# A change to a kernel

A Trainium2 kernel in raw Bass. Each change is traced through the code before it is run; then its result is given, and at the end why.

## The inputs

From the reference program:

~~~python
kernel_name = 'mk_conv_preact_d2_conv_nhwc512_r2_6c1608'
~~~

The reference program's inputs, by name, type and shape:

~~~text
x: float32 [8, 32, 32, 256]
L0_conv_qkv_w: float32 [768, 256]
L0_conv_qkv_b: float32 [768]
L0_conv_bias_table: float32 [225, 16]
L1_conv_W: float32 [256, 256]
L1_conv_b: float32 [256]
~~~

## The kernel

This version passes the check below. Parts that the changes do not touch are left out, as marked.

~~~python
import concourse.bass as bass
from concourse import mybir
from contextlib import ExitStack
import itertools
def swin_attention_then_lif_kernel(nc, image, x, qkv_w, qkv_b, bias_table, lif_w, lif_b, out):
    f32, f32r = mybir.dt.float32, mybir.dt.float32r
    f16, bf16, i32 = mybir.dt.float16, mybir.dt.bfloat16, mybir.dt.int32
    ALU = mybir.AluOpType
    ACT = mybir.ActivationFunctionType
    AX = mybir.AxisListType
    SAMPLES, HEIGHT, WIDTH, C = image
    WIN = 8
    WS = WIN * WIN
    HEADS = bias_table.shape[1]
    D = C // HEADS
    HALVES = C // 128
    WROWS = HEIGHT // WIN
    WCOLS = WIDTH // WIN
    ROWS = SAMPLES * WROWS
    PAIRS = ROWS * 2
    ROWTOK = WCOLS * WS
    QUADS = 4
    QK_SCALE = float(D) ** -0.5
    TAU = 2.0
    EPS = 1e-5
    GROUP = C // 32
    MASK = -100.0
    OUTS = 3 * C + C
    PV_N = 2 * (D + 1)
    WIN_N = QUADS * PV_N
    ctx = ExitStack()
    with ctx:
        def sb(name, shape, dt):
            return ctx.enter_context(nc.sbuf_tensor(name, shape, dt))
        def sem(name):
            return ctx.enter_context(nc.semaphore(name))
        xc = sb("xc", [128, ROWS, HALVES * ROWTOK], f32)
        w_hi = sb("w_hi", [128, HALVES, 3 * C], f32r)
        w_lo = sb("w_lo", [128, HALVES, 3 * C], f32r)
        w_lif = sb("w_lif", [128, HALVES, C], f32)
        b_rows = sb("b_rows", [128, C], f32r)
        b_cols = sb("b_cols", [128, 3 * HALVES], f32)
# ... lines 43 to 53 stand in the diff
        neg_mean = sb("neg_mean", [128, (SAMPLES + 1) * HALVES], f32)
        rstd = sb("rstd", [128, (SAMPLES + 1) * HALVES], f32)
        shift = sb("shift", [128, (SAMPLES + 1) * HALVES], f32)
# ... lines 57 to 59 left out
        w_raw = sb("w_raw", [128, HALVES, OUTS], f32)
        bias_sum = w_raw[:, :, :].rearrange("p h (n j) -> p h n j", j=WS)
        bias_raw = sb("bias_raw", [128, WS * HEADS], f32)
        masks = sb("masks", [128, 4, WS], f32)
        bits = sb("bits", [128, 3], i32)
        flags = sb("flags", [128, 2], f32)
        xn = [sb(f"xn{i}", [128, HALVES * ROWTOK], f32) for i in range(2)]
        xn_hi = [sb(f"xn_hi{i}", [128, HALVES * ROWTOK], f32r) for i in range(2)]
        xn_lo = [sb(f"xn_lo{i}", [128, HALVES * ROWTOK], f32r) for i in range(2)]
# ... lines 69 to 77 stand in the diff
        p_hi = [sb(f"p_hi{i}", [128, 2 * QUADS, 2, WS], f16) for i in range(2)]
        p_lo = [sb(f"p_lo{i}", [128, 2 * QUADS, 2, WS], f16) for i in range(2)]
        neg_max = sb("neg_max", [128, 128], f16)
        max_rows = [sb(f"max_rows{i}", [128, 128], f16) for i in range(2)]
        b_raw = probs[:, :, :, :].rearrange("p g w i -> p (g w i)")[:, 0:C]
        recip = sb("recip", [128, HALVES, 2, 2 * QUADS], f32)
        attn = [sb(f"attn{i}", [128, HALVES, 2 * QUADS, D], f32) for i in range(2)]
        attn_cm = [sb(f"attn_cm{i}", [128, HALVES, 128], f32) for i in range(2)]
        unit = [sb(f"unit{i}", [128, HALVES * ROWTOK], f32) for i in range(4)]
        charged = [sb(f"charged{i}", [128, HALVES * ROWTOK], f32) for i in range(2)]
        first_charge = probs[:, :, :, :].rearrange("p g w i -> p (g w i)")[:, 0:HALVES * ROWTOK]
        membrane = sb("membrane", [128, HALVES * ROWTOK], f32)
        max_ps, score_ps, pv_ps, proj_ps = [
            ctx.enter_context(nc.psum_tensor(name, [128, 2, 512], f32))
            for name in ("max_ps", "score_ps", "pv_ps", "proj_ps")]
# ... lines 93 to 99 stand in the diff
        setup_act = sem("setup_act")
        setup_dve = sem("setup_dve")
        summed = sem("summed")
        bias_hi_done = sem("bias_hi_done")
        bias_q_done = sem("bias_q_done")
        bias_lo_done = sem("bias_lo_done")
# ... lines 106 to 120 left out
        k_ps_done = sem("k_ps_done")
        v_ps_done = sem("v_ps_done")
        q_flat_done = sem("q_flat_done")
# ... lines 124 to 132 stand in the diff
        max_ps_done = sem("max_ps_done")
        neg_max_done = sem("neg_max_done")
        max_turned = sem("max_turned")
        max_rows_done = sem("max_rows_done")
        score_ps_done = sem("score_ps_done")
        p_hi_done = sem("p_hi_done")
# ... lines 139 to 152 left out
        def wait(eng, s, value):
            if not isinstance(value, int) or value > 0:
                eng.wait_ge(s, value)
        def one(tensor, row):
            return tensor[:, bass.ds(row, 1), :].rearrange("p a n -> p (a n)")
        def run(eng, body):
# ... lines 159 to 166 stand in the diff
            return isinstance(n, int) and n < lag
        def norm_beside(s, k):
            if has_sample(s, 1):
                return s + 1, (s + 1) * HALVES, HALVES, k
            return SAMPLES, 0, EARLY, k - 3
        def norm_roots(eng, step_done, before, norm, first, width):
            cols = bass.ds(first, width)
            half, product, factor = (tiny[i][:, 0:width] for i in (3, 6, 7))
            roots = [root_guess[:, 0:width].bitcast(f32), tiny[4][:, 0:width], tiny[5][:, 0:width], rstd[:, cols]]
            eng.wait_ge(norm_dve, norm * NORM_STEPS + NORM_STEPS)
            for i in range(NEWTONS):
                done = before + 4 * i
                eng.tensor_tensor(product, roots[i], roots[i], ALU.mult).then_inc(step_done, 1)
                eng.wait_ge(step_done, done + 1)
                eng.tensor_tensor(factor, product, half, ALU.mult).then_inc(step_done, 1)
                eng.wait_ge(step_done, done + 2)
                eng.tensor_tensor(product, three_halves[:, 0:width], factor, ALU.subtract).then_inc(step_done, 1)
                eng.wait_ge(step_done, done + 3)
                eng.tensor_tensor(roots[i + 1], roots[i], product, ALU.mult).then_inc(step_done, 1)
                eng.wait_ge(step_done, done + 4)
            eng.tensor_tensor(shift[:, cols], neg_mean[:, cols], rstd[:, cols], ALU.mult).then_inc(norm_ready, 1)
        def is_last_pair(n):
            return isinstance(n, int) and n == PAIRS - 1
        def is_last_row(row, ahead=1):
# ... lines 191 to 193 left out
        def over_y(eng, body):
            for y in range(WROWS):
                body(y)
        BODY = 2 * WROWS
# ... lines 198 to 210 stand in the diff
        NORM_STEPS = 6
        ROOT_STEPS = 4 * NEWTONS
        def v_part(w, e):
            return proj_ps[w * WS:(w + 1) * WS, 0, :].rearrange("p (n e d) -> p n e d", e=2, d=D)[:, :, e, :]
        def v_block(buf, w, e):
            return buf[e * WS:(e + 1) * WS, :, :, w, e, 0:D].rearrange("p t n d -> p (t n) d")
        free_averages = proj_ps[:, 0, 0:2 * NORMS]
        spare_averages = pv_ps[:, 0, 512 - 2 * NORMS:512]
        block = ctx.enter_context(nc.Block())
        @block.sync
        def _(sp):
            for y in range(WROWS):
                sp.dma_start(xc[:, y, :], x[0, :, y, :]).then_inc(first_loaded[y], 16)
            sp.dma_start(w_raw[:, :, 0:3 * C], qkv_w.rearrange("(h p) n -> p h n", p=128)).then_inc(w_loaded, 16)
            span = 2 * WIN - 1
            for yj in range(WIN):
                src = bass.AP(tensor=bias_table.tensor, offset=yj * span * HEADS,
                              ap=[[HEADS, WIN], [span * HEADS, WIN], [1, WIN * HEADS]])
                for part in range(2):
                    rows = slice(part * WS + yj * WIN, part * WS + (yj + 1) * WIN)
                    sp.dma_start(bias_raw[rows, :], src).then_inc(tab_loaded, 16)
# ... lines 232 to 270 stand in the diff
                    sp.wait_ge(x_loaded, row * 16 + (WROWS if k == 0 else WROWS + 1) * 16)
                    for y in ((0, 1) if k == 0 else (k // 2 + 1,)):
                        sp.dma_start(one(xc, row + (2 * WROWS + y - k // 2)), x[bass.ds(s + 2, 1), :, y, :].rearrange("s p n -> (s p) n"))\
# ... lines 274 to 276 left out
            run(sp, pair)
            def store_units(y):
                for t in range(SAMPLES):
                    sp.wait_ge(spike_done, y * SAMPLES + (t + 1))
                    sp.dma_start(out[t, :, bass.ds(y, 1), :].rearrange("p y n -> p (y n)"), one(xc, y + t * WROWS))\
                      .then_inc(stored, 16)
            over_y(sp, store_units)
            sp.wait_ge(stored, 16 * ROWS)
        @block.gpsimd
        def _(pool):
            pool.memset(ident[:, :], 0.0).then_inc(const_step, 1)
# ... lines 288 to 290 left out
            pool.affine_select(out=ident[:, :], in_=ident[:, :], compare_op=ALU.not_equal, fill=1.0, base=0,
# ... lines 292 to 302 left out
            pool.memset(neg_max[:, :], 0.0).then_inc(const_step, 1)
            def ones_of_values(buf):
                for e in range(2):
                    for t in range(2):
                        last = pool.memset(buf[e * WS:(e + 1) * WS, t, :, :, e, D:D + 1], 1.0)
# ... lines 308 to 311 left out
            def low_part(slot, done):
                pool.wait_ge(xn_hi_done, done)
                pool.tensor_tensor(xn_lo[slot][:, :], xn[slot][:, :], xn_hi[slot][:, :].bitcast(f32), ALU.subtract)\
# ... lines 315 to 321 left out
            pool.wait_ge(xn_lo_done, 2)
            for buf in v_hi[1:]:
                last = ones_of_values(buf)
# ... lines 325 to 334 stand in the diff
            pool.wait_ge(bias_lo_done, 2)
            def add_attention(m, row, p):
                pool.wait_ge(attn_kept, m + 1)
                tokens = one(xc, row).rearrange("p (h n) -> p h n", h=HALVES)[:, :, p * 128:(p + 1) * 128]
                pool.tensor_tensor(tokens, tokens, attn_cm[p][:, :, :], ALU.add).then_inc(x1_done, 1)
            def pair(n, row, k, s):
                p = k % 2
                norm, first, width, stage = norm_beside(s, k)
                if p == 0 and not is_last_row(row, 2):
                    low_part(k // 2 % 2, row + 3)
                if stage == 2 and has_sample(s, 1):
                    norm_roots(pool, root_pool, (norm - 1) * ROOT_STEPS, norm, first, width)
                wait(pool, pv_ps_done, n - 1)
                for h in range(HALVES):
                    pool.wait_ge(p_hi_done, n * 2 + (h + 1))
                    quads = slice(h * QUADS, (h + 1) * QUADS)
                    pool.tensor_tensor(p_lo[p][:, quads, :, :].rearrange("p g w i -> p (g w i)"),
                                       probs[:, quads, :, :].rearrange("p g w i -> p (g w i)"),
                                       p_hi[p][:, quads, :, :].rearrange("p g w i -> p (g w i)"), ALU.subtract)\
# ... lines 354 to 356 left out
                if stage == 1 and not has_sample(s, 1):
                    norm_roots(pool, root_pool, (norm - 1) * ROOT_STEPS, norm, first, width)
                if isinstance(n, int) and n in (3, 4):
# ... lines 360 to 362 left out
                    pool.wait_ge(bias_lo_done, n)
            run(pool, pair)
            for p in range(2):
                add_attention(PAIRS - 2 + p, ROWS - 1, p)
            norm_roots(pool, root_pool, SAMPLES * ROOT_STEPS, SAMPLES + 1, EARLY, HALVES)
# ... lines 368 to 375 stand in the diff
            def normed(dst, row, sample, norm, halves=range(HALVES)):
                act.wait_ge(norm_ready, norm)
                for h in halves:
                    col = bass.ds(sample * HALVES + h, 1)
                    last = act.activation(dst[:, h * ROWTOK:(h + 1) * ROWTOK],
                                          one(xc, row)[:, h * ROWTOK:(h + 1) * ROWTOK], ACT.Identity,
                                          bias=shift[:, col], scale=rstd[:, col])
                return last
            def normalise(row, sample, slot, norm, done, halves=range(HALVES)):
                if 0 in halves:
                    wait(act, xn_lo_done, done - 1)
                last = normed(xn[slot], row, sample, norm, halves)
                if HALVES - 1 in halves:
                    last.then_inc(xn_done, 1)
            def xn_high(slot, done):
                act.wait_ge(xn_done, done)
                wait(act, v_ps_done, done - 2)
                act.activation(xn_hi[slot][:, :], xn[slot][:, :], ACT.Copy).then_inc(xn_hi_done, 1)
            def with_bias(flat, first):
                for h in range(HALVES):
                    tok = slice(h * ROWTOK, (h + 1) * ROWTOK)
                    last = act.activation(flat[:, HI, tok], proj_ps[:, first // 2, tok], ACT.Identity,
                                          bias=b_cols[:, first + h:first + h + 1])
# ... lines 399 to 409 stand in the diff
                for e in range(2):
                    last = act.activation(v_block(v_hi[slot], w, e), v_part(w, e), ACT.Copy)
# ... lines 412 to 439 stand in the diff
            k_high(1)
            act.wait_ge(const_step, 8)
            v_high(0, 1, 0)
# ... lines 443 to 452 left out
            act.activation(w_lif[:, :, :], w_lif[:, :, :], ACT.Copy, scale=1.0 / TAU)
            def keep_attention(m, p):
                wait(act, x1_done, m - 1)
                act.wait_ge(attn_turned, m + 1)
                for h in range(HALVES):
                    last = act.activation(attn_cm[p][:, h, :], proj_ps[:, 1, h * 128:(h + 1) * 128], ACT.Identity,
                                          bias=b_cols[:, 2 * HALVES + h:2 * HALVES + h + 1])
                last.then_inc(attn_kept, 1)
            def unit_normed(y, t):
                wait(act, h_ps_done, y * SAMPLES + (t - 3))
                normed(unit[t % 4], y + t * WROWS, t, SAMPLES + (2 if t == SAMPLES - 1 else 1)).then_inc(unit_ready, 1)
            def pair(n, row, k, s):
# ... lines 465 to 467 left out
                if is_last_pair(n):
# ... lines 469 to 475 left out
                            normalise(row + 3, sample, nxt % 2, sample + 1, row + 3, (h,))
                        if not is_last_row(row, 2):
                            (q_high, k_high)[h](row + 3)
# ... lines 479 to 485 stand in the diff
                wait(act, pv_ps_done, n - 1)
                for h in range(HALVES):
                    wait(act, p_lo_done, n * 2 + (h - 1))
                    act.wait_ge(score_ps_done, n * 2 + (h + 1))
                    quads = slice(h * QUADS, (h + 1) * QUADS)
                    act.activation(probs[:, quads, :, :].rearrange("p g w i -> p (g w i)"), score_ps[:, h, :], ACT.Exp)
                    act.activation(p_hi[p][:, quads, :, :].rearrange("p g w i -> p (g w i)"), score_ps[:, h, :], ACT.Exp)\
                       .then_inc(p_hi_done, 1)
# ... lines 494 to 498 left out
            def lif_units(y):
                for t in range(SAMPLES):
                    if t == (1 if is_first(y, 1) else 2):
                        act.wait_ge(p_lo_done, 2 * PAIRS)
                        act.wait_ge(h_ps_done, y * SAMPLES + 1)
                        act.activation(first_charge, banks[0], ACT.Copy).then_inc(first_done, 1)
# ... lines 505 to 511 left out
            over_y(act, lif_units)
        @block.vector
        def _(dve):
# ... lines 515 to 522 stand in the diff
                    last = dve.bn_stats(stats[:, bass.ds(at, 1), h, :].rearrange("p a n -> p (a n)"),
                                        one(xc, row)[:, h * ROWTOK:(h + 1) * ROWTOK])
                return last
# ... lines 526 to 533 left out
            def step(instruction, norm, number):
                instruction.then_inc(norm_dve, 1)
                dve.wait_ge(norm_dve, norm * NORM_STEPS + number)
            def norm_moments(norm, stats, samples):
# ... lines 538 to 540 left out
                step(last, norm, 1)
            def norm_means(norm, first, width, averages):
                wait(dve, norm_ready, norm)
# ... lines 544 to 549 left out
            def norm_variances(norm, width, averages):
# ... lines 551 to 553 left out
                dve.tensor_scalar(root_guess[:, 0:width], tiny[3][:, 0:width].bitcast(i32), -0.5, float(0x5f3759df - (1 << 22)),
                                  ALU.mult, ALU.add).then_inc(norm_dve, 1)
# ... lines 556 to 559 left out
            for j, bit in enumerate((4, 32)):
                last = dve.tensor_scalar(bits[:, j + 1:j + 2], bits[:, 0:1], bit, None, ALU.bitwise_and)
            last.then_inc(mask_step, 1)
            dve.wait_ge(setup_dve, 2)
            dve.memset(masks[:, 1, :].rearrange("p (y x) -> p y x", x=WIN)[:, :, WIN // 2:WIN], 1.0)
            dve.memset(masks[:, 2, WS // 2:WS], 1.0).then_inc(mask_step, 1)
# ... lines 566 to 568 left out
            for v in (1, 2):
                last = dve.tensor_scalar(masks[:, v, :], masks[:, v, :], flags[:, v - 1:v], MASK, ALU.not_equal, ALU.mult)
            last.then_inc(mask_step, 1)
            dve.wait_ge(mask_step, 4)
            dve.tensor_tensor(masks[:, 3, :], masks[:, 1, :], masks[:, 2, :], ALU.min).then_inc(mask_step, 1)
            norm_means(0, 0, HALVES, free_averages)
# ... lines 575 to 599 stand in the diff
            dve.wait_ge(setup_dve, 4)
            def bias_variant(v):
                table = bias_raw[:, :].rearrange("p (j h) -> p h j", h=HEADS)[:, :, ::-1]
                wait(dve, bias_lo_done, v - 1)
                wait(dve, bias_q_done, v - 1)
                dve.tensor_tensor(bias_sum[:, v % 2, :, :], table, masks[:, v:v + 1, :].to_broadcast([128, HEADS, WS]), ALU.add)\
                   .then_inc(summed, 1)
            def low_with_bias(flat, first):
                for h in range(HALVES):
                    tok = slice(h * ROWTOK, (h + 1) * ROWTOK)
                    last = dve.scalar_tensor_tensor(flat[:, LO, tok], proj_ps[:, first // 2, tok],
                                                    b_cols[:, first + h:first + h + 1], flat[:, HI, tok], ALU.add, ALU.subtract)
# ... lines 612 to 622 stand in the diff
                    dve.wait_ge(v_hi_done, 2 * done + (w - 1))
                    for e in range(2):
                        last = dve.tensor_tensor(v_block(v_lo[slot], w, e), v_part(w, e), v_block(v_hi[slot], w, e), ALU.subtract)
                last.then_inc(v_lo_done, 1)
            def maxima(n):
                dve.wait_ge(max_ps_done, n + 1)
                dve.tensor_reduce(neg_max[:, :].rearrange("p (m n) -> p m n", m=2)[:, :, 0:8],
                                  max_ps[:, :, :].rearrange("p m (n j) -> p m n j", j=WS), AX.X, ALU.max,
                                  negate=True).then_inc(neg_max_done, 1)
            def attention_out(m, k, beside=None):
# ... lines 633 to 635 left out
                wait(dve, attn_turned, m - 1)
                heads = pv_ps[:, :, 0:2 * WIN_N].rearrange("p h (w n d) -> p h w n d", w=2, d=D + 1)
                dve.reciprocal(recip[:, :, :, :], heads[:, :, :, :, D]).then_inc(recip_done, 1)
                dve.wait_ge(recip_done, m + 1)
                for w in range(2):
                    rows = slice(w * WS, (w + 1) * WS)
                    last = dve.tensor_tensor(attn[k % 2][rows, :, :, :], heads[rows, :, w, :, 0:D],
                                             recip[rows, :, w, :].unsqueeze(3).to_broadcast([WS, HALVES, 2 * QUADS, D]),
# ... lines 644 to 652 left out
            dve.tensor_tensor(b_rows[32:33, :], b_raw[32:33, :], b_rows[32:33, :].bitcast(f32), ALU.subtract).then_inc(rows_done, 1)
# ... lines 654 to 661 left out
            def pair(n, row, k, s):
                p = k % 2
                nxt = (k // 2 + 1) % WROWS
                norm, first, width, stage = norm_beside(s, k)
# ... lines 666 to 701 left out
            def lif_units(y):
                for t in range(SAMPLES):
# ... lines 704 to 707 left out
                    else:
                        dve.wait_ge(h_ps_done, m + 1)
                        wait(dve, spike_done, y * SAMPLES + (t - 1))
# ... lines 711 to 714 left out
                    if t < SAMPLES - 1:
                        dve.scalar_tensor_tensor(membrane[:, :], level, 1.0, level,
                                                 ALU.is_lt, ALU.mult).then_inc(reset_done, 1)
# ... lines 718 to 732 left out
        def _(pe):
# ... lines 734 to 744 left out
            def project_unit(bank, tokens):
                for h in range(HALVES):
                    dst = bank[:, h * ROWTOK:(h + 1) * ROWTOK]
# ... lines 748 to 752 left out
            def project_channels(bank, first, high, low):
                for h in range(HALVES):
                    dst = bank[:, h * ROWTOK:(h + 1) * ROWTOK]
                    cols = slice(first + h * 128, first + (h + 1) * 128)
# ... lines 757 to 762 left out
            def project_tokens(dst, tile, first, slot):
                cols = slice(first, first + C)
                for c in range(HALVES):
                    tok = slice(c * ROWTOK + tile * 128, c * ROWTOK + (tile + 1) * 128)
                    pe.matmul(dst, xn_hi[slot][:, tok], w_hi[:, c, cols], start=(c == 0), stop=False)
                    pe.matmul(dst, xn_hi[slot][:, tok], w_lo[:, c, cols], start=False, stop=False)
                    last = pe.matmul(dst, xn_lo[slot][:, tok], w_hi[:, c, cols], start=False, stop=(c == HALVES - 1))
                return last
            def project_q(slot, r):
                pe.wait_ge(xn_lo_done, r + 1)
                wait(pe, v_lo_done, r)
                project_channels(banks[6], 0, xn_hi[slot], xn_lo[slot]).then_inc(q_ps_done, 1)
            def project_k(slot, r, kept=0):
                wait(pe, attn_kept, kept)
                project_channels(banks[7], C, xn_hi[slot], xn_lo[slot]).then_inc(k_ps_done, 1)
            def project_v(slot, r):
                pe.wait_ge(q_lo_done, r + 1)
                for p in range(2):
                    last = project_tokens(proj_ps[:, 0, p * C:(p + 1) * C], p, 2 * C, slot)
# ... lines 782 to 844 stand in the diff
                if p == 0:
                    pe.wait_ge(v_lo_done, row + 1)
                wait(pe, attn_done, m)
                if beside:
                    beside()
                for h in range(HALVES):
# ... lines 851 to 857 stand in the diff
            def turn_attention(m, p):
                pe.wait_ge(attn_done, m + 1)
                wait(pe, attn_kept, m)
                tokens = attn[p][:, :, :, :].rearrange("p h n d -> p (h n d)")
# ... lines 862 to 868 stand in the diff
            project_q(1, 1)
            pe.wait_ge(k_lo_done, 1)
# ... lines 871 to 873 left out
            await_max_operands(0, 0, 0)
# ... lines 875 to 878 left out
            def pair(n, row, k, s):
# ... lines 880 to 883 left out
                    project_q(k // 2 % 2, row + 2)
                    project_k(k // 2 % 2, row + 2, n - 2)
# ... lines 886 to 896 stand in the diff
                    beside = lambda: average_means(norm, width, spare_averages)
# ... lines 898 to 903 stand in the diff
                elif beside:
                    beside()
                if p == 1 and not is_last_row(row, 2):
                    pe.wait_ge(k_lo_done, row + 3)
                if not is_first(n, 2):
                    turn_attention(n - 2, p)
                if is_last_pair(n):
# ... lines 911 to 915 left out
            def lif_units(y):
                for t in range(SAMPLES):
                    m = y * SAMPLES + t
                    wait(pe, spike_done, m - 7)
# ... lines 920 to 928 left out
def kernel(**inputs):
# ... lines 930 to 935 left out
    rows, cols, halves = height // 8, width // 8, channels // 128
# ... lines 937 to 947 left out
    for name, array in laid_out.items():
# ... lines 949 to 957 left out
~~~

## The check

Each version is built for the chip and then run in the instruction-level simulator with its race detector on. The run must end, and the outputs must be finite and agree with the reference within bounds. A version can fail by a data race, a semaphore race, a deadlock, NaN or inf, wrong values, a read of memory that it has not written, or a refusal by the build. The simulator fills memory that was never written with NaN and refuses most reads of bytes that still belong to an earlier tile. The race detector takes semaphore waits and drains, with what follows from them, as order. Queue order serves between TensorE's matmuls and transposes, except in the row-tile case below; on another engine it does not order a compute instruction's write after an earlier compute instruction's read, whatever the distance. It also counts as data races, when nothing orders them, two engines on one PSUM bank and 32-partition quadrant, reads included; two matmuls from different row tiles of one tiling mode into one bank and quadrant; and two Pool instructions in which different Q7 cores both read or both write the same 16 partitions, the cores being counted from each operand's start partition. A wait on an engine's compute instruction covers its earlier compute instructions. Most reads of SBUF or PSUM bytes last written under another tensor's name are refused, padding included.

## Change 1, to the kernel above

~~~diff
--- before.py
+++ after.py
@@ -43,11 +43,11 @@
         ones_r = sb("ones_r", [128, ROWTOK], f32r)
         ident = sb("ident", [128, 128], f32)
         ident_h = sb("ident_h", [128, 128], f16)
-        both_parts = sb("both_parts", [128, 2, WS], f16)
+        flip = sb("flip", [128, WS], f16)
         group_avg = sb("group_avg", [128, 128], f32)
-        pick_max = sb("pick_max", [128, 2 * HALVES, 128], f16)
-        bias_k = sb("bias_k", [128, 4, 2 * QUADS, 128], f16)
-        bias_q = sb("bias_q", [128, 4, 2, HALVES, 128], f16)
+        pick_max = sb("pick_max", [128, 2 * QUADS, WS], f16)
+        bias_s = sb("bias_s", [128, 2, 4, QUADS, 2, WS], f16)
+        bias_q = sb("bias_q", [128, 4, 2, QUADS * WS], f16)
         x_stats = sb("x_stats", [128, WROWS, HALVES, 6], f32)
         x1_stats = sb("x1_stats", [128, ROWS, HALVES, 6], f32)
         moments = sb("moments", [128, SAMPLES * HALVES, 2], f32)
@@ -69,9 +69,7 @@
         q_flat = sb("q_flat", [128, 2, HALVES * ROWTOK], f16)
         k_flat = sb("k_flat", [128, 2, HALVES * ROWTOK], f16)
         q_stack = [sb(f"q_stack{i}", [128, QUADS, HALVES * WCOLS, WS], f16) for i in range(2)]
-        k_stack = [sb(f"k_stack{i}", [128, QUADS, HALVES * WCOLS, 128], f16) for i in range(2)]
-        q_spill = [nc.dram_tensor(f"q_spill{i}", [2, 32, QUADS, HALVES * ROWTOK], f16).ap() for i in range(2)]
-        k_spill = [[nc.dram_tensor(f"k_spill{i}{part}", [32, QUADS, HALVES * ROWTOK], f16).ap() for part in ("hi", "lo")] for i in range(2)]
+        k_stack = [sb(f"k_stack{i}", [128, QUADS, HALVES * WCOLS, WS], f16) for i in range(2)]
         v_hi = [sb(f"v_hi{i}", [128, 2, HALVES * QUADS, 2, 2, D + 1], f16) for i in range(WROWS)]
         v_lo = [sb(f"v_lo{i}", [128, 2, HALVES * QUADS, 2, 2, D + 1], f16) for i in range(WROWS)]
         probs = sb("probs", [128, 2 * QUADS, 2, WS], f32)
@@ -93,7 +91,6 @@
         banks = [t[:, j, :] for t in (max_ps, score_ps, pv_ps, proj_ps) for j in range(2)]
         w_loaded = sem("w_loaded")
         lif_loaded = sem("lif_loaded")
-        stack_cleared = sem("stack_cleared")
         tab_loaded = sem("tab_loaded")
         b_loaded = sem("b_loaded")
         const_step = sem("const_step")
@@ -124,9 +121,6 @@
         k_hi_done = sem("k_hi_done")
         v_hi_done = sem("v_hi_done")
         q_lo_done = sem("q_lo_done")
-        q_spilled = sem("q_spilled")
-        k_hi_spilled = sem("k_hi_spilled")
-        k_lo_spilled = sem("k_lo_spilled")
         stacked = [sem(f"stacked{i}") for i in range(2)]
         k_lo_done = sem("k_lo_done")
         v_lo_done = sem("v_lo_done")
@@ -159,8 +153,11 @@
             for s in range(SAMPLES):
                 for k in range(BODY):
                     body(s * BODY + k, s * WROWS + k // 2, k, s)
-        def slot_total(row, y, per):
-            return (row + (2 - y % 2)) * (per // 2)
+        def stacked_total(row):
+            return (row // 2 + 1) * STACKS
+        def await_moved(eng, r):
+            if r > 0:
+                eng.wait_ge(stacked[(r - 1) % 2], stacked_total(r - 1))
         def has_sample(s, ahead):
             return not isinstance(s, int) or s + ahead < SAMPLES
         def is_first(n, lag):
@@ -198,13 +195,14 @@
         LO, HI = 0, 1
         STACKS = 12 * 16
         W_SCALES = ((0, C, QK_SCALE), (C, 2 * C, 1.0), (2 * C, 3 * C, 1.0))
-        def w_columns(tile, first, c, h, ordered):
-            cols = tile[:, c, first + h * 128:first + (h + 1) * 128]
+        def w_blocks(tile, first, c, ordered):
             if first == 2 * C:
-                return cols
+                return [tile[:, c, first:first + C]]
+            blocks = [tile[:, c, first + h * 128:first + (h + 1) * 128] for h in range(HALVES)]
             if ordered:
-                return cols.rearrange("p (r g) -> p r g", g=QUADS)
-            return cols.rearrange("p (g r) -> p r g", g=QUADS)
+                return [block.rearrange("p (e d g) -> p e d g", e=2, g=QUADS) for block in blocks]
+            blocks = [block.rearrange("p (g e d) -> p e d g", g=QUADS, e=2) for block in blocks]
+            return [blocks[0], blocks[1][:, ::-1, :, :]]
         NORMS = SAMPLES * HALVES
         EARLY = NORMS - HALVES
         NEWTONS = 3
@@ -232,39 +230,26 @@
             for y in range(WROWS):
                 sp.dma_start(xc[:, WROWS + y, :], x[1, :, y, :]).then_inc(x_loaded, 16)
             sp.dma_start(w_lif[:, :, :], lif_w.rearrange("(h p) n -> p h n", p=128)).then_inc(lif_loaded, 16)
-            def spill(flat, part, spilled, kept):
-                sp.dma_start(kept.rearrange("r g n -> (r g) n"), flat[:, part, :]).then_inc(spilled, 16)
-            def spill_q(slot):
-                sp.dma_start(q_spill[slot].rearrange("t r g n -> (r g) t n"), q_flat[:, :, :]).then_inc(q_spilled, 16)
-            def stack_q(slot, rows, kept):
-                sp.dma_start(q_stack[slot][rows, :, :, :].rearrange("r g n i -> r (g n i)"), kept).then_inc(stacked[slot], 16)
-            def stack_k(slot, first, part, quads):
-                for e in range(2):
-                    rows = slice(first + e * D, first + (e + 1) * D)
-                    sp.dma_start(k_stack[slot][rows, quads, :, e * WS:(e + 1) * WS],
-                                 k_spill[slot][part][e * D:(e + 1) * D, quads, :].rearrange("d g (n j) -> d (g n) j", j=WS))\
+            def stack(slot, stacks, term, flat, part):
+                for r in range(2):
+                    first = r * WS + term * D
+                    sp.dma_start(stacks[slot][first:first + D, :, :, :].rearrange("d g n i -> d g (n i)"),
+                                 flat[r * WS:(r + 1) * WS, part, :])\
                       .then_inc(stacked[slot], 16)
             def move_q_and_k(slot, r):
-                sp.wait_ge(k_hi_done, r + 1)
-                spill(k_flat, HI, k_hi_spilled, k_spill[slot][0])
-                sp.wait_ge(k_lo_done, r + 1)
-                spill_q(slot)
+                sp.wait_ge(q_flat_done, r + 1)
                 if not is_first(r, 2):
                     sp.wait_ge(score_ps_done, 4 * (r - 2) + 4)
-                spill(k_flat, LO, k_lo_spilled, k_spill[slot][1])
-                sp.wait_ge(k_hi_spilled, (r + 1) * 16)
-                stack_k(slot, 0, 0, slice(0, QUADS))
-                stack_k(slot, 32, 0, slice(0, 2))
-                stack_k(slot, 64, 0, slice(2, QUADS))
-                sp.wait_ge(q_spilled, (r + 1) * 16)
-                stack_q(slot, slice(0, 64), q_spill[slot].rearrange("t r g n -> (t r) (g n)"))
-                stack_q(slot, slice(64, 96), q_spill[slot][HI].rearrange("r g n -> r (g n)"))
-                sp.wait_ge(k_lo_spilled, (r + 1) * 16)
-                stack_k(slot, 64, 1, slice(0, 2))
-                stack_k(slot, 32, 1, slice(2, QUADS))
-            sp.wait_ge(stack_cleared, 1)
+                stack(slot, q_stack, 0, q_flat, HI)
+                stack(slot, q_stack, 2, q_flat, HI)
+                sp.wait_ge(k_hi_done, r + 1)
+                stack(slot, k_stack, 0, k_flat, HI)
+                stack(slot, k_stack, 1, k_flat, HI)
+                sp.wait_ge(q_lo_done, r + 1)
+                stack(slot, q_stack, 1, q_flat, LO)
+                sp.wait_ge(k_lo_done, r + 1)
+                stack(slot, k_stack, 2, k_flat, LO)
             move_q_and_k(0, 0)
-            sp.wait_ge(stack_cleared, 2)
             move_q_and_k(1, 1)
             def pair(n, row, k, s):
                 if k % 2 == 0 and k < BODY - 2 and has_sample(s, 2):
@@ -325,10 +310,12 @@
             last.then_inc(const_step, 1)
             def bias_low(v):
                 pool.wait_ge(bias_hi_done, v + 1)
-                pool.tensor_tensor(bias_k[WS:128, v, :, :].rearrange("p g (e j) -> p (g e) j", e=2),
-                                   bias_sum[WS:128, v % 2, :, :],
-                                   bias_k[WS:128, v, :, :].rearrange("p g (e j) -> p (g e) j", e=2), ALU.subtract)\
-                    .then_inc(bias_lo_done, 1)
+                for h in range(HALVES):
+                    half = slice(h * WS, (h + 1) * WS)
+                    last = pool.tensor_tensor(bias_s[half, 1, v, :, :, :].rearrange("p g e i -> p (g e) i"),
+                                              bias_sum[half, v % 2, h * 2 * QUADS:(h + 1) * 2 * QUADS, ::-1],
+                                              bias_s[half, 0, v, :, :, :].rearrange("p g e i -> p (g e) i"), ALU.subtract)
+                last.then_inc(bias_lo_done, 1)
             pool.wait_ge(const_step, 10)
             bias_low(0)
             bias_low(1)
@@ -368,8 +355,12 @@
         @block.scalar
         def _(act):
             act.dma_start(b_cols[:, 2 * HALVES:], qkv_b[:, 2 * HALVES:]).then_inc(b_loaded, 16)
-            for g in range(QUADS):
-                act.dma_start(b_cols[bass.ds(g, 32, step=QUADS), 0:2 * HALVES], qkv_b[32 * g:32 * g + 32, 0:2 * HALVES]).then_inc(b_loaded, 16)
+            biases = qkv_b.rearrange("(g e d) c -> e d g c", g=QUADS, e=2)
+            for col in range(0, 2 * HALVES, HALVES):
+                act.dma_start(b_cols[:, col:col + 1], biases[:, :, :, col:col + 1], allow_slow_non_contiguous=True).then_inc(b_loaded, 16)
+                for r in range(2):
+                    act.dma_start(b_cols[r * WS:(r + 1) * WS, col + 1:col + 2], biases[1 - r, :, :, col + 1:col + 2],
+                                  allow_slow_non_contiguous=True).then_inc(b_loaded, 16)
             act.wait_ge(setup_dve, 1)
             for r in (0, 32):
                 act.dma_start(b_raw[r:r + 1, 0:C], lif_b.rearrange("(o c) -> o c", o=1)).then_inc(b_loaded, 16)
@@ -399,11 +390,11 @@
                 return last
             def q_high(done):
                 act.wait_ge(q_ps_done, done)
-                wait(act, q_spilled, 16 * (done - 1))
+                await_moved(act, done - 1)
                 with_bias(q_flat, 0).then_inc(q_flat_done, 1)
             def k_high(done):
                 act.wait_ge(k_ps_done, done)
-                wait(act, k_hi_spilled, 16 * (done - 1))
+                await_moved(act, done - 1)
                 with_bias(k_flat, HALVES).then_inc(k_hi_done, 1)
             def v_high(slot, done, w):
                 act.wait_ge(v_ps_done, done)
@@ -412,28 +403,27 @@
                 last.then_inc(v_hi_done, 1)
             def bias_high(v):
                 act.wait_ge(summed, v + 1)
-                for r in range(2):
+                heads = bias_sum[:, v % 2, :, :].rearrange("p (h m q e) j -> p h e m q j", h=2, m=2, q=2)
+                rows_of = bias_q[:, v, :, :].rearrange("p q (m h j) -> p h m q j", m=2, h=2)
+                for r, h in itertools.product(range(2), range(HALVES)):
                     half = slice(r * WS, (r + 1) * WS)
-                    last = act.activation(bias_q[half, v, :, :, :].rearrange("p q h n -> p h q n"),
-                                          bias_sum[half, v % 2, :, :].rearrange("p (h m q e) j -> p m h q (e j)", h=2, m=2, q=2)[:, r, :, :, :],
-                                          ACT.Copy)
+                    last = act.activation(rows_of[half, h, :, :, :], heads[half, h, r ^ h, :, :, :], ACT.Copy)
                 last.then_inc(bias_q_done, 1)
-                act.activation(bias_k[:, v, :, :].rearrange("p g (e j) -> p (g e) j", e=2),
-                               bias_sum[:, v % 2, :, :], ACT.Copy).then_inc(bias_hi_done, 1)
-            act.wait_ge(setup_dve, 2)
-            for slot in range(2):
-                act.activation(k_stack[slot][:, :, :, :].rearrange("p g n j -> p (g n j)").bitcast(f32),
-                               ones_r[:, 0:1].bitcast(f32).to_broadcast([128, QUADS * HALVES * WCOLS * 64]), ACT.Copy, scale=0.0)\
-                   .then_inc(stack_cleared, 1)
+                for h in range(HALVES):
+                    half = slice(h * WS, (h + 1) * WS)
+                    last = act.activation(bias_s[half, 0, v, :, :, :].rearrange("p g e i -> p (g e) i"),
+                                          bias_sum[half, v % 2, h * 2 * QUADS:(h + 1) * 2 * QUADS, ::-1], ACT.Copy)
+                last.then_inc(bias_hi_done, 1)
             act.wait_ge(w_loaded, 16)
             for first, end, scale in W_SCALES:
-                for c, h in itertools.product(range(HALVES), range(HALVES)):
-                    last = act.activation(w_columns(w_hi, first, c, h, True), w_columns(w_raw, first, c, h, False), ACT.Copy, scale=scale)
+                for c in range(HALVES):
+                    for high, raw in zip(w_blocks(w_hi, first, c, True), w_blocks(w_raw, first, c, False)):
+                        last = act.activation(high, raw, ACT.Copy, scale=scale)
                 last.then_inc(setup_act, 1)
             normalise(0, 0, 0, 1, 0)
             xn_high(0, 1)
             normalise(1, 0, 1, 1, 1)
-            act.wait_ge(setup_dve, 4)
+            act.wait_ge(setup_dve, 3)
             act.activation(b_rows[:, :], b_raw, ACT.Copy).then_inc(setup_act, 1)
             q_high(1)
             xn_high(1, 2)
@@ -479,7 +469,7 @@
                 if v_now:
                     v_high(nxt, row + 2, 0)
                 act.wait_ge(max_turned, n + 1)
-                act.activation(max_rows[p][:, :], max_ps[:, 0, :].bitcast(f16)[:, 0:128], ACT.Copy)\
+                act.activation(max_rows[p][:, :].rearrange("p (q i) -> p q i", q=2), max_ps[:, :, 0:WS], ACT.Copy)\
                     .then_inc(max_rows_done, 1)
                 if v_now:
                     v_high(nxt, row + 2, 1)
@@ -515,8 +505,6 @@
             dve.memset(b_raw, 0.0).then_inc(setup_dve, 1)
             dve.memset(ones_r[:, :].bitcast(f32), 1.0)
             dve.memset(three_halves[:, :], 1.5)
-            for slot in range(2):
-                dve.memset(q_stack[slot][96:128, 2:QUADS, :, :].rearrange("r g n i -> r (g n i)").bitcast(f32), 0.0)
             dve.memset(masks[:, :, :], 0.0).then_inc(setup_dve, 1)
             def row_stats(stats, at, row):
                 for h in range(HALVES):
@@ -575,25 +563,28 @@
             norm_spreads(0, HALVES)
             for r in range(2):
                 half = slice(r * WS, (r + 1) * WS)
-                dve.tensor_copy(both_parts[half, :, :], ident[half, half].unsqueeze(1).to_broadcast([WS, 2, WS]))
+                dve.tensor_copy(flip[half, :], ident[half, half][:, ::-1])
             dve.tensor_copy(ident_h[:, :], ident[:, :]).then_inc(mask_step, 1)
             dve.wait_ge(mask_step, 6)
             for r in range(2):
                 half = slice(r * WS, (r + 1) * WS)
-                dve.tensor_copy(pick_max[half, :, :].rearrange("p v (e j) -> p (v e) j", e=2),
-                                ident_h[half, r * WS:r * WS + 8].unsqueeze(2).to_broadcast([WS, 8, WS]))
+                dve.tensor_copy(pick_max[half, :, :], ident_h[half, r * WS:r * WS + 2 * QUADS].unsqueeze(2).to_broadcast([WS, 2 * QUADS, WS]))
+            dve.wait_ge(b_loaded, 16 * 9)
+            dve.tensor_scalar(b_cols[:, 0:HALVES], b_cols[:, 0:HALVES], QK_SCALE, None, ALU.mult)
+            for r in (0, 32):
+                last = dve.tensor_scalar(b_raw[r:r + 1, 0:C], b_raw[r:r + 1, 0:C], 1.0 / TAU, None, ALU.mult)
+            last.then_inc(setup_dve, 1)
             norm_variances(0, HALVES, free_averages)
             norm_roots(dve, root_dve, 0, 0, 0, HALVES)
             for n, (first, end, scale) in enumerate(W_SCALES):
                 dve.wait_ge(setup_act, n + 1)
-                for c, h in itertools.product(range(HALVES), range(HALVES)):
-                    last = dve.scalar_tensor_tensor(w_columns(w_lo, first, c, h, True), w_columns(w_raw, first, c, h, False), scale,
-                                                    w_columns(w_hi, first, c, h, True).bitcast(f32), ALU.mult, ALU.subtract)
-            last.then_inc(setup_dve, 1)
-            dve.wait_ge(b_loaded, 16 * 7)
-            dve.tensor_scalar(b_cols[:, 0:HALVES], b_cols[:, 0:HALVES], QK_SCALE, None, ALU.mult)
-            for r in (0, 32):
-                last = dve.tensor_scalar(b_raw[r:r + 1, 0:C], b_raw[r:r + 1, 0:C], 1.0 / TAU, None, ALU.mult)
+                for c in range(HALVES):
+                    for low, raw, high in zip(w_blocks(w_lo, first, c, True), w_blocks(w_raw, first, c, False), w_blocks(w_hi, first, c, True)):
+                        if first > 0:
+                            last = dve.tensor_tensor(low, raw, high.bitcast(f32), ALU.subtract)
+                        else:
+                            for e in range(2):
+                                last = dve.scalar_tensor_tensor(low[:, e], raw[:, e], scale, high[:, e].bitcast(f32), ALU.mult, ALU.subtract)
             last.then_inc(setup_dve, 1)
             dve.wait_ge(tab_loaded, 16 * 2 * WIN)
             dve.wait_ge(mask_step, 5)
@@ -612,11 +603,11 @@
                 return last
             def q_low(done):
                 dve.wait_ge(q_flat_done, done)
-                wait(dve, q_spilled, 16 * (done - 1))
+                await_moved(dve, done - 1)
                 low_with_bias(q_flat, 0).then_inc(q_lo_done, 1)
             def k_low(done):
                 dve.wait_ge(k_hi_done, done)
-                wait(dve, k_lo_spilled, 16 * (done - 1))
+                await_moved(dve, done - 1)
                 low_with_bias(k_flat, HALVES).then_inc(k_lo_done, 1)
             def v_low(slot, done):
                 for w in range(2):
@@ -782,63 +773,65 @@
                 last.then_inc(v_ps_done, 1)
             def variant(k, w):
                 return 2 * (k // 2 == WROWS - 1) + (2 * (k % 2) + w == WCOLS - 1)
+            halves = [slice(r * WS, (r + 1) * WS) for r in range(2)]
+            stacks_of = [slice(r * WS, r * WS + 3 * D) for r in range(2)]
             def await_max_operands(m, row, k):
                 if k % 2 == 0:
-                    pe.wait_ge(stacked[k // 2 % 2], slot_total(row, k // 2, STACKS))
+                    pe.wait_ge(stacked[k // 2 % 2], stacked_total(row))
                 if is_first(m, 8):
                     pe.wait_ge(bias_q_done, variant(k, 1) + 1)
             def max_scores(k):
                 slot = k // 2 % 2
-                halves = [slice(r * WS, (r + 1) * WS) for r in range(2)]
-                for w in range(2):
-                    for mid, rows in enumerate(halves):
+                first, last_variant = variant(k, 0), variant(k, 1)
+                for r, rows in enumerate(halves):
+                    for q, queries in enumerate(halves):
+                        biases = bias_q[rows, first:last_variant + 1, q, :]
+                        if last_variant == first:
+                            biases = biases.to_broadcast([WS, 2, QUADS * WS])
+                        pe.matmul(max_ps[queries, r, :].rearrange("p (w n) -> p w n", w=2), ident_h[rows, rows], biases,
+                                  start=True, stop=False)
+                for w, m, h in itertools.product(range(2), range(2), range(HALVES)):
+                    col = ((2 * w + m) * 2 + h) * WS
+                    at = h * WCOLS + 2 * (k % 2) + w
+                    for r, rows in enumerate(stacks_of):
                         for q, queries in enumerate(halves):
-                            pe.matmul(max_ps[queries, mid, w * 256:(w + 1) * 256], ident_h[rows, rows],
-                                      bias_q[rows, variant(k, w), q, :, :].rearrange("p h n -> p (h n)"),
-                                      start=(w == 0), stop=False)
-                for w in range(2):
-                    for h in range(HALVES):
-                        col = (2 * w + h) * 128
-                        at = h * WCOLS + 2 * (k % 2) + w
-                        for mid, rows in enumerate(halves):
-                            for q, queries in enumerate(halves):
-                                last = pe.matmul(max_ps[queries, mid, col:col + 128], q_stack[slot][rows, 2 * mid + q, at, :],
-                                                 k_stack[slot][rows, 2 * mid + q, at, :],
-                                                 start=False, stop=(w == 1 and h == 1))
+                            last = pe.matmul(max_ps[queries, r, col:col + WS], q_stack[slot][rows, 2 * m + q, at, :],
+                                             k_stack[slot][rows, 2 * m + q, at, :],
+                                             start=False, stop=(w == 1 and m == 1 and h == 1))
                 last.then_inc(max_ps_done, 1)
-            def scores(n, row, k, before_tiles):
+            def scores(n, row, k):
                 slot, p = k // 2 % 2, k % 2
-                for mid in range(2):
-                    wait(pe, p_hi_done, n * 2 + (mid - 1))
-                    for h in range(HALVES):
-                        for q in range(2):
-                            for w in range(2):
-                                col = (2 * h + q) * 128 + w * WS
-                                dst = score_ps[:, mid, col:col + WS]
-                                at = h * WCOLS + 2 * p + w
-                                pe.matmul(dst, bias_k[:, variant(k, w), h * QUADS + 2 * mid + q, :], both_parts[:, 0, :],
-                                          start=(h == 0 and q == 0 and w == 0), stop=False)
-                                if (mid, h, q, w) == (1, 1, 1, 1):
-                                    before_tiles()
-                                pe.matmul(dst, k_stack[slot][0:96, 2 * mid + q, at, :], q_stack[slot][0:96, 2 * mid + q, at, :],
-                                          start=False, stop=False)
-                    if mid == 0:
-                        turn_maxima(n)
-                halves = [slice(r * WS, (r + 1) * WS) for r in range(2)]
-                for w in range(2):
-                    for h in range(HALVES):
-                        for mid, rows in enumerate(halves):
-                            for e, keys in enumerate(halves):
-                                dst = score_ps[keys, mid, :].rearrange("p (h q w i) -> p h w q i", h=2, q=2, w=2)[:, h, w, :, :]
-                                last = pe.matmul(dst, pick_max[rows, 2 * w + h, keys],
-                                                 max_rows[p][rows, :].rearrange("p (q i) -> p q i", q=2),
-                                                 start=False, stop=(w == 1 and h == 1))
-                            if w == 1 and h == 1:
-                                last.then_inc(score_ps_done, 1)
+                for g, w in itertools.product(range(QUADS), range(2)):
+                    col = (2 * g + w) * WS
+                    for h, e in itertools.product(range(HALVES), range(2)):
+                        at = h * WCOLS + 2 * p + w
+                        rows = stacks_of[e ^ h]
+                        pe.matmul(score_ps[halves[e], h, col:col + WS], k_stack[slot][rows, g, at, :], q_stack[slot][rows, g, at, :],
+                                  start=(g == 0 and w == 0), stop=False)
+                first, last_variant = variant(k, 0), variant(k, 1)
+                for part in range(2):
+                    for h, e in itertools.product(range(HALVES), range(2)):
+                        biases = bias_s[halves[h], part, first:last_variant + 1, :, e, :].rearrange("p v g i -> p g v i")
+                        if last_variant == first:
+                            biases = biases.to_broadcast([WS, QUADS, 2, WS])
+                        pe.matmul(score_ps[halves[e], h, :].rearrange("p (g w i) -> p g w i", g=QUADS, w=2), flip[halves[h], :], biases,
+                                  start=False, stop=False)
+                pe.wait_ge(max_rows_done, n + 1)
+                for w, m in itertools.product(range(2), range(2)):
+                    for h, e in itertools.product(range(HALVES), range(2)):
+                        rows = halves[e ^ h]
+                        dst = score_ps[halves[e], h, :].rearrange("p (m q w i) -> p m w q i", m=2, q=2, w=2)[:, m, w, :, :]
+                        last = pe.matmul(dst, pick_max[rows, (2 * w + m) * 2 + h, :],
+                                         max_rows[p][rows, :].rearrange("p (q i) -> p q i", q=2),
+                                         start=False, stop=(w == 1 and m == 1))
+                        if w == 1 and m == 1 and e == 1:
+                            last.then_inc(score_ps_done, 1)
             def turn_maxima(n):
                 pe.wait_ge(neg_max_done, n + 1)
-                pe.transpose(max_ps[:, 0, :].bitcast(f16)[:, 0:128], neg_max[:, :], ident_h[:, :])\
-                  .then_inc(max_turned, 1)
+                for q, queries in enumerate(halves):
+                    for rows in halves:
+                        last = pe.matmul(max_ps[rows, q, 0:WS], neg_max[queries, rows], ident_h[queries, queries], start=True, stop=True)
+                last.then_inc(max_turned, 1)
             def weigh_values(m, row, k, beside=None):
                 p = k % 2
                 pe.wait_ge(p_lo_done, m * 2 + 2)
@@ -851,7 +844,7 @@
                     cols = pv_ps[:, h, 0:2 * WIN_N].rearrange("p (w g n) -> p w g n", w=2, g=QUADS)
                     for g in range(QUADS):
                         for at, (pp, vv) in enumerate(((p_hi, v_hi), (p_hi, v_lo), (p_lo, v_hi))):
-                            last = pe.matmul(cols[:, :, g, :], pp[p][:, g // 2 * 4 + h * 2 + g % 2, :, :].rearrange("p w i -> p (w i)"),
+                            last = pe.matmul(cols[:, :, g, :], pp[p][:, h * QUADS + g, :, :].rearrange("p w i -> p (w i)"),
                                              vv[k // 2][:, p, h * QUADS + g, :, :, :].rearrange("p w e d -> p w (e d)"),
                                              start=(at == 0), stop=(at == 2))
                 last.then_inc(pv_ps_done, 1)
@@ -862,7 +855,7 @@
                 for h in range(HALVES):
                     last = pe.transpose(proj_ps[:, 1, h * 128:(h + 1) * 128], tokens[:, h * 128:(h + 1) * 128], ident[:, :])
                 last.then_inc(attn_turned, 1)
-            pe.wait_ge(setup_dve, 3)
+            pe.wait_ge(setup_dve, 4)
             project_q(0, 0)
             project_k(0, 0)
             project_v(0, 0)
@@ -886,11 +879,9 @@
                 if is_first(n, 8):
                     pe.wait_ge(bias_lo_done, variant(k, 1) + 1)
                 following = (n + 1, row + 1 if p else row, (k + 1) % BODY)
-                def await_tile_operands():
-                    pe.wait_ge(max_rows_done, n + 1)
-                    if not is_last_pair(n):
-                        await_max_operands(*following)
-                scores(n, row, k, await_tile_operands)
+                wait(pe, p_hi_done, n * 2)
+                turn_maxima(n)
+                scores(n, row, k)
                 norm, _, width, stage = norm_beside(s, k)
                 beside = None
                 if stage == 0:
@@ -898,6 +889,7 @@
                 if stage == 1:
                     beside = lambda: average_variances(norm, width, spare_averages)
                 if not is_last_pair(n):
+                    await_max_operands(*following)
                     max_scores(following[2])
                 if not is_first(n, 1):
                     weigh_values(n - 1, row if p else row - 1, (k - 1) % BODY, beside)
~~~

### Trace

1. Hunks in order.
- Buffers: `both_parts` becomes `flip`, `bias_k` becomes `bias_s`; `pick_max` and `bias_q` are reshaped.
- `k_stack` narrows to WS columns; the DRAM spills go.
- `stack_cleared`, `q_spilled`, `k_hi_spilled`, `k_lo_spilled` go.
- `stacked_total` and `await_moved` replace `slot_total`.
- `w_blocks` orders channels as (e d g), with e reversed in half 1.
- SP: `stack` copies SBUF to SBUF and counts on `stacked[slot]`.
- Pool: `bias_low` works per partition half.
- ACT: new `b_cols` DMAs; `q_high`/`k_high` call `await_moved`; `bias_high` is rewritten; the `k_stack` clear goes; the `setup_dve` wait moves from 4 to 3; `max_rows` is read from both `max_ps` banks.
- DVE: the `q_stack` memset goes; `flip` and `pick_max` are filled; bias scaling moves ahead of `w_lo`; `b_loaded` target is 16*9; `q_low`/`k_low` call `await_moved`.
- PE: `max_scores`, `scores`, `turn_maxima` are rewritten as 64-wide tiles; the `p_hi` index changes; the `setup_dve` wait moves from 3 to 4; `pair` is reordered.

2. Sizes. The old stack offsets 0/32/64 with two `e` blocks give D=16. The rearranges give HEADS=16, C=256, HALVES=2, WCOLS=4, ROWTOK=256. `k_stack` drops from 8192 to 4096 bytes per slot; `bias_s` takes the 8192 bytes that `bias_k` took. Space shrinks.

3. `b_loaded`. One DMA, then col=0 and col=2 with 1+2 each, then two for `b_raw`: 1+6+2=9, matching `16 * 9`. How the builder pairs a [128,1] destination with a [2,16,4,1] source is not in the printed lines.

4. `setup_dve`. Values 1 and 2 are the memsets, 3 is now the bias scaling, 4 is `w_lo`. ACT reads `b_raw` and `b_cols` after `wait_ge(setup_dve, 3)`. PE reads `w_lo` after 4, which also covers `flip`, `ident_h` and `pick_max`, all earlier on DVE. `bias_variant` overwrites `w_raw` after `dve.wait_ge(setup_dve, 4)`, and that follows `setup_act` 3. Does the earlier `b_loaded` wait block? Its DMAs need only `setup_dve` 1, the first DVE instruction. The removed `act.wait_ge(setup_dve, 2)` guarded the removed clear; ACT's next DVE-fed read waits `norm_ready`.

5. `stacked` counts. Six `stack` calls of two DMAs give 12*16=192=STACKS per row. `stacked_total`: row 0→192, row 1→192, row 2→384, row 5→576, equal to the old formula, for example (5+1)*96=576. Every wait names a full total.

6. Can row r+2's increments meet a wait meant for row r? They are issued after `q_flat_done` r+3 and `score_ps_done` 4r+4. PE's wait for row r precedes those scores. ACT's wait for row r is in `q_high(r+2)`, before `q_high(r+3)`. For DVE, `q_high(r+3)` needs `project_q`, which waits `v_lo_done` r+2; the order of `q_low`, `k_low`, `v_low` in DVE's `pair` is left out.

7. Reuse of flats and stacks. `q_high(done)` writes row done-1 and waits for all 12 DMAs of row done-2, so `q_flat` and `k_flat` are free. `score_ps_done` increments at w=1, m=1, e=1 for h=0 and h=1: two per pair, four per row. `4 * (r - 2) + 4` is the last matmul of row r-2, which covers its stack reads.

8. Written bytes. `first = r*64 + term*16` fills partitions 0:48 and 64:112; `stacks_of` reads exactly those, so the removed clears are not missed. `bias_q` is written for all (r,h); `bias_s` part 0 by ACT and part 1 by Pool, each on both halves. PE reads them after `bias_q_done` and `bias_lo_done`.

9. Deadlock. At setup `q_high(2)` needs row 0's stacks, which need `k_lo_done` 1, as `q_spilled` did. In `pair`, `q_high(row+3)` needs row+1's stacks, which need the scores of row-1, already issued. In PE's pair: `p_hi_done` 2n, `neg_max_done` n+1, `max_rows_done` n+1, each produced from earlier PE work. No cycle in the printed lines.

10. Pool `bias_low`. h=0 uses partitions 0:64 with cores 0–3, the natural mapping. h=1 uses 64:128 with cores 0–3. The two share no 16-partition group, and all three operands of each start at the same partition, so within `bias_low` each group stays with one core.

11. `max_ps`. In `max_scores`, bank r is written by `ident_h[rows, rows]` and `q_stack[rows]` with rows starting at r*64: row tile r. In `turn_maxima`, bank q is written by `neg_max[queries, rows]`: row tile q. Each bank sees a single row tile. `turn_maxima(n)` waits `neg_max_done` n+1, past DVE's read. ACT reads columns 0:64 of both banks after `max_turned`, and `max_scores(n+1)` comes after `pe.wait_ge(max_rows_done, n + 1)`. Each quadrant pair opens with `start=True` over the whole bank.

12. `score_ps` reuse and flags. `wait(pe, p_hi_done, n * 2)` covers both Exp reads of pair n-1 in both banks. `start=(g == 0 and w == 0)` fires once per (h,e), on separate quadrant pairs, so later columns overwrite on cleared bits.

13. `score_ps` row tiles. The destination is `score_ps[halves[e], h]` in all three phases.
- QK phase: `rows = stacks_of[e ^ h]`.
- Bias phase: `flip[halves[h], :]` and `bias_s[halves[h], ...]`.
- Maximum phase: `rows = halves[e ^ h]`.

Operand start partitions, QK/bias/maximum:
- (h0,e0): 0/0/0
- (h0,e1): 64/0/64
- (h1,e0): 64/64/64
- (h1,e1): 0/64/0

For e=1, partitions 64:128 of bank 0 are written from row tile 64, then 0, then 64; bank 1 mirrors this.

14. Are those writes in one tiling mode, and is anything between them? The bias and maximum matmuls both have 64 rows and 64 columns, so they share a mode even if the 48-row QK matmuls were counted apart. Between QK and bias there is no wait. Between bias and maximum stands only `pe.wait_ge(max_rows_done, n + 1)`. That increment follows `max_turned` n+1, which `turn_maxima(n)` raises before `scores` begins, so it says nothing of the bias matmuls. The Trainium skill, "PSUM — Partial Sum Buffer", states that different row tiles may not access one bank together, that software must synchronise them, and that such writes collide on the chip. The check likewise denies queue order across row tiles. The pair is unordered at n=0, at middle pairs and at the last pair alike.

15. Remaining places. Moving operands total 512 columns, one bank. `h * QUADS + g` matches score columns (2g+w)*64 in bank h. The maximum in row tile r, column index (2w+m)*2+h, is head e=r^h, and `pick_max[halves[e ^ h], (2w+m)*2+h]` selects it. New engine operands have at most three free dimensions, and `scalar_tensor_tensor` is split by e. The stack DMA pairs 64 source partitions with a [16,4,512] destination; as written neither side steps partitions in a later dimension, and the lowering is not in the printed lines.

16. Weighing. Counts, initialisation and waits close in steps 3 to 12. The fault of steps 13 and 14 is certain on every schedule and arises in `scores(0)`, before any output exists. A build refusal of the new DMA shapes would come earlier, but no printed line shows one. The forecast is a data race on `score_ps` partitions 64:128, between matmuls of different row tiles.

Verdict before the run: it fails with a data race (chance of passing: 10 in 100).

### Result

The version failed with a data race.

~~~text
PsumBankConflict: PSUM bank conflict (core 0): PE WRITE(score_ps) and the earlier PE WRITE(score_ps) both use PSUM bank 2, partitions 64-95, and nothing orders them: the earlier instruction is PE instruction #144 and engine PE is only synchronized with PE instructions through #110. PSUM collision: two Tensor Engine matmuls from different row tiles (stationary operands at SBUF partitions 64 and 0, tiling mode 64x64) write the same PSUM bank quadrant (partitions 64-127 and 64-127) without ordering. The PE array runs different row tiles of one tiling mode concurrently; on trn2 this is NRT error 1004 (PSUM_COLLISION) at 4 or more fp32 columns per matmul and silently wrong sums at 1-2 columns.
Prior Instruction I-5154 :  PE Matmult out=[dt.float32@score_ps_set+65984:[[1024, 64], [1, 64]]] in=[dt.float16@q_stack0_set+132672:[[2048, 48], [1, 64]], dt.float16@k_stack0_set+132672:[[2048, 48], [1, 64]]] start_tensor_calc=False stop_tensor_calc=False tile_size=(64, 64) tile_position=(64, 64) 
Current Instruction I-5158 :  PE Matmult out=[dt.float32@score_ps_set+65536:[[1024, 64], [1, 512]]] in=[dt.float16@bias_s_set+64:[[4096, 64], [128, 4], [0, 2], [1, 64]], dt.float16@flip_set:[[64, 64], [1, 64]]] start_tensor_calc=False stop_tensor_calc=False tile_size=(64, 64) tile_position=(0, 64) 
~~~

## Trying a fix

Steps 13 and 14 found this. Instruction I-5154 reads `q_stack0` and `k_stack0` from partition 64, I-5158 reads `bias_s` and `flip` from partition 0, and both write bank 2, partitions 64-127. The repair must store and read each bias at half `e ^ h`.

~~~diff
--- before.py
+++ after.py
@@ -311,9 +311,9 @@
             def bias_low(v):
                 pool.wait_ge(bias_hi_done, v + 1)
-                for h in range(HALVES):
-                    half = slice(h * WS, (h + 1) * WS)
-                    last = pool.tensor_tensor(bias_s[half, 1, v, :, :, :].rearrange("p g e i -> p (g e) i"),
-                                              bias_sum[half, v % 2, h * 2 * QUADS:(h + 1) * 2 * QUADS, ::-1],
-                                              bias_s[half, 0, v, :, :, :].rearrange("p g e i -> p (g e) i"), ALU.subtract)
+                for h, e in itertools.product(range(HALVES), range(2)):
+                    half = slice((e ^ h) * WS, ((e ^ h) + 1) * WS)
+                    by_head = bias_sum[half, v % 2, :, :].rearrange("p (h g e) j -> p h g e j", h=HALVES, g=QUADS)
+                    last = pool.tensor_tensor(bias_s[half, 1, v, :, e, :], by_head[:, h, :, e, ::-1],
+                                              bias_s[half, 0, v, :, e, :], ALU.subtract)
                 last.then_inc(bias_lo_done, 1)
             pool.wait_ge(const_step, 10)
@@ -410,8 +410,8 @@
                     last = act.activation(rows_of[half, h, :, :, :], heads[half, h, r ^ h, :, :, :], ACT.Copy)
                 last.then_inc(bias_q_done, 1)
-                for h in range(HALVES):
-                    half = slice(h * WS, (h + 1) * WS)
-                    last = act.activation(bias_s[half, 0, v, :, :, :].rearrange("p g e i -> p (g e) i"),
-                                          bias_sum[half, v % 2, h * 2 * QUADS:(h + 1) * 2 * QUADS, ::-1], ACT.Copy)
+                for h, e in itertools.product(range(HALVES), range(2)):
+                    half = slice((e ^ h) * WS, ((e ^ h) + 1) * WS)
+                    by_head = bias_sum[half, v % 2, :, :].rearrange("p (h g e) j -> p h g e j", h=HALVES, g=QUADS)
+                    last = act.activation(bias_s[half, 0, v, :, e, :], by_head[:, h, :, e, ::-1], ACT.Copy)
                 last.then_inc(bias_hi_done, 1)
             act.wait_ge(w_loaded, 16)
@@ -812,8 +812,8 @@
                 for part in range(2):
                     for h, e in itertools.product(range(HALVES), range(2)):
-                        biases = bias_s[halves[h], part, first:last_variant + 1, :, e, :].rearrange("p v g i -> p g v i")
+                        biases = bias_s[halves[e ^ h], part, first:last_variant + 1, :, e, :].rearrange("p v g i -> p g v i")
                         if last_variant == first:
                             biases = biases.to_broadcast([WS, QUADS, 2, WS])
-                        pe.matmul(score_ps[halves[e], h, :].rearrange("p (g w i) -> p g w i", g=QUADS, w=2), flip[halves[h], :], biases,
+                        pe.matmul(score_ps[halves[e], h, :].rearrange("p (g w i) -> p g w i", g=QUADS, w=2), flip[halves[e ^ h], :], biases,
                                   start=False, stop=False)
                 pe.wait_ge(max_rows_done, n + 1)
~~~

Every write of a given `score_ps` half and bank now comes from row tile `e ^ h` in all three phases. The table is loaded into both partition halves and `flip` is filled in both, so values should hold. Each half of `bias_s` still receives both `e` blocks, with one final increment and no added space. The split copies could meet a view restriction, or a later fault could have been hidden, but the printed counts and Pool core mapping stay consistent. Chance of passing: 85 in 100.

The patched version passed the check.

The pass confirms the regrouped `bias_s` and its reads in the simulator; the patched version was not run on a chip. The patch cures the fault and keeps the 64-wide tiles, at the price of four copies and four subtractions per variant instead of two each. "The repair must store and read each bias at half `e ^ h`" is too strong: waits between the phases in `scores` could also order them. The four edits were tested only together.

## Why change 1 failed

The rule comes from the Trainium skill, "PSUM — Partial Sum Buffer": matmuls from different row tiles of one tiling mode may not write one bank and quadrant unordered. The check adds that queue order does not order them.

Before the change, the 64-row matmuls in `scores` took `rows` from `mid`, which also chose the bank, so each bank of `score_ps` had one 64-row tile.

The skill page reports error 1004 on the chip for such writes at four or more fp32 columns per matmul.

The trace in hindsight. Steps 13 and 14 decided it. Step 14 rested its finding on bias against maximum, doubting whether the 48-row QK matmuls share the mode; the message shows `tile_size=(64, 64)` for them, so QK against bias is met first. The bias-against-maximum pair vanishes in the patched version too. The DMA lowering doubts of steps 3 and 15 are settled for the build and the simulator, which accepted them. Step 6 left DVE's wait resting on left-out lines, but it needs none of them: row r+2's increments follow `score_ps_done` of row r, hence the increments that the wait counted. Step 2 inferred the sizes, and the 48-row and 64-column patterns agree with them.

To carry over. When a change makes matmuls use row tiles smaller than the whole array, tabulate for each PSUM bank and quadrant the row tile of every matmul that writes it. Two different row tiles of one tiling mode need an order between them, such as a wait on the earlier matmul, or a layout that keeps one row tile for each bank and quadrant; here a 48-row matmul counted as 64x64.
